# A change to a kernel

A Trainium2 kernel in raw Bass. Each change is traced through the code before it is run; then its result is given, and at the end why.

## The inputs

The reference program's inputs, by name, type and shape:

~~~text
L0_attn_x: float32 [16, 256, 128]
L0_attn_Wq: float32 [128, 128]
L0_attn_bq: float32 [128]
L0_attn_Wk: float32 [128, 128]
L0_attn_bk: float32 [128]
L0_attn_Wv: float32 [128, 128]
L0_attn_bv: float32 [128]
L0_attn_Wo: float32 [128, 128]
L0_attn_bo: float32 [128]
L0_ffn_gate_w: float32 [32, 128]
L0_ffn_gate_bias: float32 [32]
L0_ffn_expert_gate: float32 [32, 64, 128]
L0_ffn_expert_up: float32 [32, 64, 128]
L0_ffn_expert_down: float32 [32, 128, 64]
L0_ffn_shared_gate: float32 [128, 128]
L0_ffn_shared_up: float32 [128, 128]
L0_ffn_shared_down: float32 [128, 128]
~~~

## The kernel

This version passes the check below. Parts that the changes do not touch are left out, as marked.

~~~python
import concourse.bass as bass
from concourse import mybir
from contextlib import ExitStack
TOKENS, DIM = 4096, 128
SEQ, HEADS, HEAD_DIM = 256, 16, 8
EXPERTS, INTER = 32, 64
EXPERT_GROUPS, TOP_K, TOP_GROUPS = 4, 8, 2
ROUTED_SCALING = 2.5
LN_EPS = 1e-5
GROUP = 512
GROUPS = TOKENS // GROUP
TILES = GROUP // 128
SEQS = GROUP // SEQ
CHUNK = 64
CHUNKS = SEQ // CHUNK
QUADS = HEADS // 4
BLOCKS = EXPERTS * INTER // 128 + 1
ROUTED = BLOCKS - 1
PIECES = 4
PIECE = ROUTED // PIECES
SLOTS = BLOCKS
HEAD_SLOTS = 5
LAG = 3
POOL_LOWS = (9, 10, 11)
VECTOR_LOWS = BLOCKS - len(POOL_LOWS)
CONST_COLS = {"ident": 128, "block": 128, "tri": 64, "ones": 16, "lower": 16, "head": 4}
def attention_moe_kernel(nc, xT_d, x_d, attn_w_d, attn_cols_d, bo_d, gate_bias_d,
                         up_d, down_d, const_d, out_d):
    F32, F32R = mybir.dt.float32, mybir.dt.float32r
    ALU = mybir.AluOpType
    ACT = mybir.ActivationFunctionType
    AX = mybir.AxisListType
    ctx = ExitStack()
    with ctx:
        def sb(name, shape, dt=F32):
            return ctx.enter_context(nc.sbuf_tensor(name, shape, dt))
        def sem(name):
            return ctx.enter_context(nc.semaphore(name))
        const = sb("const", [128, sum(CONST_COLS.values())])
        at, views = 0, {}
        for name, n in CONST_COLS.items():
            views[name] = const[:, at:at + n]
            at += n
        ident, block_mask, tri = views["ident"], views["block"], views["tri"]
        head_ones, lower, in_quad = views["ones"], views["lower"], views["head"]
        attn_w = sb("attn_w", [128, 4 * DIM + EXPERTS])
        wqT, wkT, wvT, woT = (attn_w[:, i * DIM:(i + 1) * DIM] for i in range(4))
        gate_wT = attn_w[:, 4 * DIM:4 * DIM + EXPERTS]
        attn_cols = sb("attn_cols", [128, 3])
        row_bias = sb("row_bias", [128, DIM])
        gate_bias = sb("gate_bias", [128, EXPERTS])
        bv_wide = sb("bv_wide", [128, 128])
        gate_hi = sb("gate_hi", [128, BLOCKS * 128], F32R)
        gate_lo = sb("gate_lo", [128, BLOCKS * 128], F32R)
        up_hi = sb("up_hi", [128, BLOCKS * 128], F32R)
        up_lo = sb("up_lo", [128, BLOCKS * 128], F32R)
        down_hi = sb("down_hi", [128, BLOCKS * 128], F32R)
        down_lo = sb("down_lo", [128, BLOCKS * 128], F32R)
        neg_half = sb("neg_half", [128, TILES])
        NC = SEQS * CHUNKS
        xT = sb("xT", [128, NC, 2, CHUNK])
        xT_once = xT[:, :, 0, :]
        qT, kT = sb("qT", [128, GROUP]), sb("kT", [128, GROUP])
        k_sum = sb("k_sum", [128, GROUP])
        q_heads = sb("q_heads", [128, 4, GROUP])
        v_pair = sb("v_pair", [128, SEQS * CHUNKS * QUADS, 4, 16])
        k_twice = sb("k_twice", [128, SEQS, CHUNKS - 1, 128])
        kv_blocks = sb("kv_blocks", [128, SEQS, CHUNKS - 1, 128])
        probs = sb("probs", [128, SEQS, QUADS, CHUNKS, 2, CHUNK])
        inv_den = sb("inv_den", [128, TILES * HEADS])
        inv_wide = sb("inv_wide", [128, TILES * HEADS, HEAD_DIM])
        inv_denT = sb("inv_denT", [128, GROUP])
        attnT = sb("attnT", [128, GROUP])
        x_tok = sb("x_tok", [128, TILES, DIM])
        resid = sb("resid", [128, TILES, DIM])
        stats = sb("stats", [128, TILES, 6])
        mean_var = sb("mean_var", [128, TILES, 2])
        var1, rstd1 = sb("var1", [128, TILES]), sb("rstd1", [128, TILES])
        x1 = [sb(f"x1_{u}", [128, TILES, DIM]) for u in range(2)]
        x1T = sb("x1T", [128, GROUP])
        x1_hi = [sb(f"x1_hi{u}", [128, GROUP], F32R) for u in range(2)]
        x1_lo = [sb(f"x1_lo{u}", [128, GROUP], F32R) for u in range(2)]
        NE = TILES * EXPERTS
        NG = TILES * EXPERT_GROUPS
# ... lines 85 to 104 left out
        var2, rstd2 = sb("var2", [128, TILES]), sb("rstd2", [128, TILES])
        out_sb = sb("out_sb", [128, TILES, DIM])
        gate_raw = weight_wide[:, :, :].rearrange("p b t -> p (b t)")[:, 0:BLOCKS * 128]
        up_raw = sb("up_raw", [128, BLOCKS * 128])[:, :]
        down_raw = sb("down_raw", [128, BLOCKS * 128])[:, :]
        weight_d = nc.dram_tensor("weight_d", (2, EXPERTS, GROUP), F32).ap()
        banks = [ctx.enter_context(nc.psum_tensor(f"bank{i}", [128, 512], F32)) for i in range(8)]
        up_banks = banks[0:3]
        y_bank = banks[3]
        mid_banks = banks[4:6]
        work_bank = banks[6]
        o_bank = banks[7]
        seq_banks = (o_bank, work_bank)
        apart, const_loaded, zeroed, w_attn_loaded = (sem(n) for n in ("apart", "const_loaded", "zeroed", "w_attn_loaded"))
        gate_loaded, up_loaded, down_loaded, gate_split, up_split, down_split, setup_chain = (
            sem(n) for n in ("gate_loaded", "up_loaded", "down_loaded", "gate_split", "up_split", "down_split", "setup_chain"))
        bias_mm, bias_done, xT_loaded, q_proj = (sem(n) for n in ("bias_mm", "bias_done", "xT_loaded", "q_proj"))
        q_exp, k_proj, k_exp, q_masked = (sem(n) for n in ("q_exp", "k_proj", "k_exp", "q_masked"))
        v_proj, v_copied, kT_turned = (sem(n) for n in ("v_proj", "v_copied", "kT_turned"))
        kT_copied, kv_ready, kv_copied, k_scanned = (sem(n) for n in ("kT_copied", "kv_ready", "kv_copied", "k_scanned"))
        qk_sum_done, scores_ready, probs_done, o_ready = (sem(n) for n in ("qk_sum_done", "scores_ready", "probs_done", "o_ready"))
        den_ready, inv_done, inv_widened, inv_turned = (sem(n) for n in ("den_ready", "inv_done", "inv_widened", "inv_turned"))
        inv_copied, attn_done, proj_ready, x_tok_loaded = (sem(n) for n in ("inv_copied", "attn_done", "proj_ready", "x_tok_loaded"))
        x_bias_done, resid_done, ln_chain, var1_done = (sem(n) for n in ("x_bias_done", "resid_done", "ln_chain", "var1_done"))
        rstd1_done, x1_done, x1_turned, x1T_copied = (sem(n) for n in ("rstd1_done", "x1_done", "x1_turned", "x1T_copied"))
        x1_hi_done, x1_lo_done, gate_ready, gate_exp = (sem(n) for n in ("x1_hi_done", "x1_lo_done", "gate_ready", "gate_exp"))
        route_chain, weight_done, weight_turned, weightT_copied = (sem(n) for n in ("route_chain", "weight_done", "weight_turned", "weightT_copied"))
        weight_written, g_ready, u_ready, silu_done = (sem(n) for n in ("weight_written", "g_ready", "u_ready", "silu_done"))
        gated_done, hidden_done, down_done, y_copied = (sem(n) for n in ("gated_done", "hidden_done", "down_done", "y_copied"))
        hidden_hi_done, hidden_lo_done, pool_lo_done = (sem(n) for n in ("hidden_hi_done", "hidden_lo_done", "pool_lo_done"))
        y_turned, resid2_done, ln2_chain, var2_done = (sem(n) for n in ("y_turned", "resid2_done", "ln2_chain", "var2_done"))
        rstd2_done, out_done, out_stored = (sem(n) for n in ("rstd2_done", "out_done", "out_stored"))
        wide_loaded = [sem(f"wide_loaded{p}") for p in range(PIECES)]
        def reached(count):
            return max(count, 0) if isinstance(count, int) else count
        def vector_lows(n):
            return n + 1 - sum(i <= n for i in POOL_LOWS)
        def schedule(slot, eng):
            def run(slots, g, u, **what):
                for n in slots:
                    slot(n, g, u, **what)
            every, head, rest = range(SLOTS), range(HEAD_SLOTS), range(HEAD_SLOTS, SLOTS)
            run(every, -2, 0, ffn=False, mid=False, front=True, tail=False)
            run(every, -1, 1, ffn=False, mid=True, front=True, tail=False)
            run(head, 0, 0, ffn=True, mid=True, front=True, tail=False)
            for g in range(GROUPS - 2):
                u = g % 2
                run(rest, g, u, ffn=True, mid=True, front=True, tail=False)
                run(head, g + 1, 1 - u, ffn=True, mid=True, front=True, tail=True)
            last = GROUPS - 1
            run(rest, last - 1, 0, ffn=True, mid=True, front=False, tail=False)
            run(head, last, 1, ffn=True, mid=False, front=False, tail=True)
            run(rest, last, 1, ffn=True, mid=False, front=False, tail=False)
            run(head, last + 1, 0, ffn=False, mid=False, front=False, tail=True)
        block = ctx.enter_context(nc.Block())
        @block.sync
        def _(sp):
            sp.dma_start(attn_w[:, :], attn_w_d).then_inc(w_attn_loaded, 16)
            sp.dma_start(attn_cols[:, :], attn_cols_d).then_inc(w_attn_loaded, 16)
            def address(value):
                return value if isinstance(value, int) else sp.snap(value)
            def slot(n, g, u, ffn, mid, front, tail):
                m, f = g + 1, g + 2
                if front and n == 5:
                    at = address(f * (2 * GROUP))
                    sp.wait_ge(v_proj, reached(SEQS * f))
                    sp.sem_inc(apart, 1)
                    sp.dma_start(xT[:, :, :, :].rearrange("p c j t -> p (c j t)"), xT_d[:, bass.ds(at, 2 * GROUP)]
                                 ).then_inc(xT_loaded, 16)
                if mid and n == 0:
                    at = address(m * GROUP)
                    sp.wait_ge(x_bias_done, reached(m))
                    sp.sem_inc(apart, 1)
                    sp.dma_start(x_tok[:, :, :], x_d[bass.ds(at, GROUP), :].rearrange("(a p) c -> p a c", p=128)
                                 ).then_inc(x_tok_loaded, 16)
                if isinstance(g, int) and g == -2 and n == 5:
                    sp.dma_start(const[:, :], const_d).then_inc(const_loaded, 16)
                    sp.dma_start(row_bias[:, :], bo_d.partition_broadcast(128)).then_inc(const_loaded, 16)
                    sp.dma_start(gate_bias[:, :], gate_bias_d.partition_broadcast(128)).then_inc(const_loaded, 16)
                    sp.dma_start(gate_raw, up_d[:, 0:BLOCKS * 128]).then_inc(gate_loaded, 16)
                    sp.dma_start(up_raw, up_d[:, BLOCKS * 128:2 * BLOCKS * 128]).then_inc(up_loaded, 16)
                    sp.dma_start(down_raw, down_d).then_inc(down_loaded, 16)
                if tail and n == 4:
                    t = g - 1
                    at = address(t * GROUP)
                    sp.wait_ge(out_done, reached(t + 1))
                    sp.sem_inc(apart, 1)
                    sp.dma_start(out_d[bass.ds(at, GROUP), :].rearrange("(a p) c -> p a c", p=128),
                                 out_sb[:, :, :]).then_inc(out_stored, 16)
                if ffn and n in (5, 9):
                    load_wide(2 + (n - 5) // 4, g, u)
                if mid and n == 14:
                    for p in range(PIECES):
                        sp.wait_ge(wide_loaded[p], reached(32 * m))
                        sp.sem_inc(apart, 1)
                    sp.wait_ge(weightT_copied, reached(m + 1))
                    sp.sem_inc(apart, 1)
                    sp.dma_start(weight_d[1 - u], weightT[:, :]).then_inc(weight_written, 16)
                if mid and n == 16:
                    for p in range(2):
                        load_wide(p, m, 1 - u)
# ... lines 206 to 221 left out
        def _(pe):
            def mm(out, lhsT, rhs, start=True, stop=True, **k):
                return nc.tensor.matmul(out, lhsT, rhs, start=start, stop=stop, **k)
            pe.wait_ge(w_attn_loaded, 32)
            pe.wait_ge(setup_chain, 1)
            mm(mid_banks[0][:, 0:DIM], bv_wide[:, :], woT).then_inc(bias_mm, 1)
            def up(n, g, u):
                if n == 0:
# ... lines 230 to 235 left out
                for k, hi, lo, ready in ((2 * n, gate_hi, gate_lo, g_ready), (2 * n + 1, up_hi, up_lo, u_ready)):
# ... lines 237 to 248 left out
                    mm(out, hi[:, cols], x1_lo[u][:, :], start=False, stop=False)
                    mm(out, lo[:, cols], x1_hi[u][:, :], start=False).then_inc(ready, 1)
            def down(n, g):
                if n in POOL_LOWS:
# ... lines 253 to 262 left out
                mm(y_bank[:, :], down_lo[:, cols], hidden_hi[h][:, :], start=False, stop=n == BLOCKS - 1
                   ).then_inc(down_done, 1)
            def scores(m, pair):
                b, q = divmod(2 * pair, QUADS)
                if pair == 0:
                    if isinstance(m, int) and m == 0:
                        pe.wait_ge(bias_done, 1)
                    pe.wait_ge(k_exp, reached(m + 1))
                    pe.wait_ge(q_masked, reached(m + 1))
                    pe.wait_ge(gate_exp, reached(m))
                    pe.wait_ge(weightT_copied, reached(m))
                else:
                    pe.wait_ge(probs_done, reached(SEQS * QUADS * m + 2 * pair))
                for c in range(CHUNKS):
                    t = slice(b * SEQ + c * CHUNK, b * SEQ + (c + 1) * CHUNK)
                    for half in range(2):
                        for i in range(2):
                            rows = slice(32 * (q + i), 32 * (q + i) + 32)
                            last = mm(mid_banks[i][64 * half:64 * half + 64, 128 * c:128 * c + 128],
                                      kT[rows, t], q_heads[rows, half:4:2, t])
                            if c == CHUNKS - 1 and half == 1:
                                last.then_inc(scores_ready, 1)
            def between_chunks(m, b):
                if b == 0:
                    pe.wait_ge(k_exp, reached(m + 1))
                    pe.wait_ge(q_exp, reached(m + 1))
                    pe.wait_ge(kv_copied, reached(SEQS * (m + 1)))
                for c in range(CHUNKS - 1):
                    t = slice(b * SEQ + (c + 1) * CHUNK, (b + 1) * SEQ)
                    mm(o_bank[:, t], kv_blocks[:, b, c, :], qT[:, t], start=c == 0, stop=False,
                       skip_group_check=True)
            def within_chunks(m, b):
                pe.wait_ge(probs_done, reached(SEQS * QUADS * m + QUADS * (b + 1)))
                for c in range(CHUNKS):
                    t = slice(b * SEQ + c * CHUNK, b * SEQ + (c + 1) * CHUNK)
                    for pair in range(2):
                        for q in range(QUADS):
                            v = v_pair[:, (b * CHUNKS + c) * QUADS + q, 2 * pair:2 * pair + 2, :]
                            last = mm(o_bank[32 * q:32 * q + 32, t], v, probs[:, b, q, c, pair, :],
                                      start=False, stop=pair == 1, skip_group_check=True)
                if b == SEQS - 1:
                    last.then_inc(o_ready, 1)
            def slot(n, g, u, ffn, mid, front, tail):
                m, f = g + 1, g + 2
                if tail and n == 0:
                    down(BLOCKS - LAG, g - 1)
                if ffn:
# ... lines 310 to 312 left out
                if mid and n == 10:
                    pe.wait_ge(x1T_copied, reached(m + 1))
                    pe.wait_ge(resid_done, reached(m + 1))
                    for i in range(TILES):
                        last = mm(mid_banks[0][:, EXPERTS * i:EXPERTS * (i + 1)],
                                  x1T[:, 128 * i:128 * i + 128], gate_wT)
                    last.then_inc(gate_ready, 1)
                if ffn and n >= LAG:
                    down(n - LAG, g)
                if tail and n == 3:
                    t = g - 1
                    pe.wait_ge(kv_copied, reached(SEQS * min(t + 3, GROUPS) if isinstance(t, int) else SEQS * (t + 3)))
                    pe.wait_ge(y_copied, reached(t + 1))
                    for i in range(TILES):
# ... lines 327 to 335 left out
                if mid and n == 2:
                    between_chunks(m, 1)
                    pe.wait_ge(qk_sum_done, reached(m + 1))
                    pe.wait_ge(probs_done, reached(SEQS * QUADS * m + 7))
                    for i in range(TILES):
                        last = mm(mid_banks[0][:, HEADS * i:HEADS * i + HEADS],
# ... lines 342 to 345 left out
                if mid and n == 4:
                    pe.wait_ge(inv_widened, reached(m + 1))
                    pe.wait_ge(probs_done, reached(SEQS * QUADS * (m + 1)))
                    for i in range(TILES):
                        wide = inv_wide[:, HEADS * i:HEADS * (i + 1), :].rearrange("p h d -> p (h d)")
                        last = nc.tensor.transpose(mid_banks[1][:, 128 * i:128 * i + 128], wide, ident)
                    last.then_inc(inv_turned, 1)
                if mid and n == 6:
                    pe.wait_ge(attn_done, reached(m + 1))
                    for i in range(TILES):
                        last = mm(mid_banks[0][:, 128 * i:128 * i + 128], attnT[:, 128 * i:128 * i + 128], woT)
                    last.then_inc(proj_ready, 1)
                if mid and n == 9:
                    pe.wait_ge(x1_done, reached(m + 1))
                    pe.wait_ge(inv_copied, reached(m + 1))
                    for i in range(TILES):
                        last = nc.tensor.transpose(mid_banks[1][:, 128 * i:128 * i + 128],
                                                   x1[1 - u][:, i, :], ident)
                    last.then_inc(x1_turned, 1)
                if front and n == 10:
                    pe.wait_ge(attn_done, reached(f))
                    pe.wait_ge(xT_loaded, reached(16 * (f + 1)))
                    mm(o_bank[:, :], wkT, xT_once).then_inc(k_proj, 1)
                    pe.wait_ge(resid2_done, reached(f - 1))
                    pe.wait_ge(kv_copied, reached(SEQS * f))
                    mm(work_bank[:, :], wqT, xT_once).then_inc(q_proj, 1)
                if front and n == 11:
                    for b in range(SEQS):
                        if b == 0:
                            pe.wait_ge(k_exp, reached(f + 1))
                        else:
                            pe.wait_ge(q_exp, reached(f + 1))
                        for c in range(CHUNKS):
                            x = xT[:, b * CHUNKS + c, :, :].rearrange("p j t -> p (j t)")
                            last = mm(seq_banks[b][:, 128 * c:128 * c + 128], x, wvT)
                        last.then_inc(v_proj, 1)
                if front and n == 13:
                    if isinstance(g, int) and g == -2:
                        pe.wait_ge(const_loaded, 48)
                    for b in range(SEQS):
                        pe.wait_ge(v_copied, reached(SEQS * f + b + 1))
                        pe.sem_inc(apart, 1)
                        for c in range(CHUNKS - 1):
                            k = kT[:, b * SEQ + c * CHUNK:b * SEQ + (c + 1) * CHUNK]
                            last = nc.tensor.transpose(seq_banks[b][0:CHUNK, 128 * c:128 * c + 128], k, ident)
                        last.then_inc(kT_turned, 1)
                if mid and n == 14:
                    pe.wait_ge(weight_done, reached(m + 1))
                    pe.wait_ge(x1_hi_done, reached(m + 1))
                    for i in range(TILES):
                        last = nc.tensor.transpose(mid_banks[1][0:EXPERTS, 128 * i:128 * i + 128],
                                                   weight[:, EXPERTS * i:EXPERTS * (i + 1)], ident)
                    last.then_inc(weight_turned, 1)
                if front and n == 15:
                    for b in range(SEQS):
                        pe.wait_ge(kT_copied, reached(SEQS * f + b + 1))
                        for c in range(CHUNKS - 1):
                            first = (b * CHUNKS + c) * QUADS
                            last = mm(seq_banks[b][:, 128 * c:128 * c + 128], k_twice[:, b, c, :],
                                      v_pair[:, first:first + QUADS, 0:4:3, :])
                        last.then_inc(kv_ready, 1)
                if front and n >= 15:
                    scores(f, n - 15)
            schedule(slot, pe)
        @block.scalar
        def _(act):
            act.wait_ge(w_attn_loaded, 32)
            def high_part(n, g):
                if n == 0:
                    act.wait_ge(gated_done, reached(BLOCKS * g + 1))
                else:
                    act.wait_ge(hidden_done, reached(ROUTED * g + n))
                act.wait_ge(down_done, reached(BLOCKS * g + (n - 2 if n >= 3 else {0: -1, 1: 0, 2: -2}[n])))
                nc.scalar.activation(hidden_hi[n % 3][:, :], units[n % 3][:, :], ACT.Copy
                                     ).then_inc(hidden_hi_done, 1)
            def slot(n, g, u, ffn, mid, front, tail):
                m, f = g + 1, g + 2
                if tail and n == 3:
                    t = g - 1
                    act.wait_ge(down_done, reached(BLOCKS * (t + 1)))
                    act.wait_ge(y_turned, reached(t))
                    nc.scalar.activation(yT[:, :], y_bank[:, :], ACT.Copy).then_inc(y_copied, 1)
                if ffn:
                    act.wait_ge(g_ready, reached(BLOCKS * g + n + 1))
# ... lines 430 to 437 left out
                if mid and n == 4:
                    act.wait_ge(inv_turned, reached(m + 1))
                    act.wait_ge(attn_done, reached(m))
                    nc.scalar.activation(inv_denT[:, :], mid_banks[1][:, :], ACT.Copy).then_inc(inv_copied, 1)
                if mid and n == 9:
                    act.wait_ge(x1_turned, reached(m + 1))
                    act.wait_ge(gate_ready, reached(m))
                    act.wait_ge(x1_lo_done, reached(m))
                    nc.scalar.activation(x1T[:, :], mid_banks[1][:, :], ACT.Copy).then_inc(x1T_copied, 1)
                    act.wait_ge(u_ready, reached(BLOCKS * (m - 1) + 1))
                    nc.scalar.activation(x1_hi[1 - u][:, :], mid_banks[1][:, :], ACT.Copy
# ... lines 449 to 454 left out
                if front and n == 10:
                    act.wait_ge(k_proj, reached(f + 1))
                    act.wait_ge(o_ready, reached(f))
                    act.wait_ge(kT_turned, reached(SEQS * f))
                    act.wait_ge(k_scanned, reached(SEQS * f))
                    nc.scalar.activation(kT[:, :], o_bank[:, :], ACT.Exp, bias=attn_cols[:, 1:2]).then_inc(k_exp, 1)
                    act.wait_ge(q_proj, reached(f + 1))
                    act.wait_ge(qk_sum_done, reached(f))
                    nc.scalar.activation(qT[:, :], work_bank[:, :], ACT.Exp, bias=attn_cols[:, 0:1]
                                         ).then_inc(q_exp, 1)
                if front and n in (11, 12):
                    b = n - 11
                    act.wait_ge(v_proj, reached(SEQS * f + b + 1))
                    if b == 0:
                        act.wait_ge(zeroed, 1)
                        act.wait_ge(kv_ready, reached(SEQS * f))
                    first = b * CHUNKS * QUADS
                    for half in range(2):
                        rows, dims = slice(64 * half, 64 * half + 64), slice(HEAD_DIM * half, HEAD_DIM * (half + 1))
                        last = nc.scalar.activation(
                            v_pair[rows, first:first + CHUNKS * QUADS, 0:4:3, dims],
                            seq_banks[b][rows, :].rearrange("p (a j d) -> p a j d", j=2, d=16)[:, :, :, dims], ACT.Copy)
                    last.then_inc(v_copied, 1)
                if front and n in (12, 13):
                    if n == 12:
                        act.wait_ge(q_exp, reached(f + 1))
                        act.wait_ge(const_loaded, 48)
                    for j in (2 * (n - 12), 2 * (n - 12) + 1):
                        last = nc.scalar.activation(q_heads[:, j, :], qT[:, :], ACT.Copy, scale=in_quad[:, j:j + 1])
                    if n == 13:
                        last.then_inc(q_masked, 1)
                if front and n == 13:
                    for b in range(SEQS):
                        act.wait_ge(kT_turned, reached(SEQS * f + b + 1))
                        for half in range(2):
                            last = nc.scalar.activation(
                                k_twice[64 * half:64 * half + 64, b, :, :].rearrange("p c t -> p (c t)"),
                                seq_banks[b][0:CHUNK, 0:128 * (CHUNKS - 1)], ACT.Copy)
                        last.then_inc(kT_copied, 1)
                if mid and n == 14:
                    act.wait_ge(weight_turned, reached(m + 1))
                    act.wait_ge(weight_written, reached(16 * m))
                    nc.scalar.activation(weightT[:, :], mid_banks[1][0:EXPERTS, :], ACT.Copy
                                         ).then_inc(weightT_copied, 1)
                if tail and n == 0:
                    high_part(BLOCKS - 1, g - 1)
                if ffn and n >= 1:
                    high_part(n - 1, g)
                if isinstance(g, int) and g == -2 and n == 14:
                    act.wait_ge(gate_loaded, 16)
                    nc.scalar.activation(gate_hi[:, :], gate_raw, ACT.Copy).then_inc(gate_split, 1)
                if isinstance(g, int) and g == -2 and n == 15:
                    act.wait_ge(up_loaded, 16)
                    nc.scalar.activation(up_hi[:, :], up_raw, ACT.Copy).then_inc(up_split, 1)
                if isinstance(g, int) and g == -1 and n == 2:
                    act.wait_ge(down_loaded, 16)
                    nc.scalar.activation(down_hi[:, :], down_raw, ACT.Copy).then_inc(down_split, 1)
            schedule(slot, act)
        @block.vector
        def _(dve):
            V = nc.vector
            dve.wait_ge(w_attn_loaded, 32)
            V.tensor_copy(bv_wide[:, :], attn_cols[:, 2:3].to_broadcast([128, 128])).then_inc(setup_chain, 1)
            V.memset(neg_half[:, :], -0.5).then_inc(setup_chain, 1)
            dve.sem_inc(resid2_done, 1)
# ... lines 520 to 523 left out
            def low_part(n, g):
                dve.wait_ge(hidden_hi_done, reached(BLOCKS * g + n + 1))
                V.tensor_tensor(hidden_lo[n % 3][:, :], units[n % 3][:, :],
                                hidden_hi[n % 3][:, :].bitcast(F32), ALU.subtract).then_inc(hidden_lo_done, 1)
            def masked_probs(m, pair):
                for i in (2 * pair, 2 * pair + 1):
                    b, q = divmod(i, QUADS)
                    dve.wait_ge(scores_ready, reached(SEQS * QUADS * m + i + 1))
                    if i == 0:
                        dve.wait_ge(o_ready, reached(m))
                    V.tensor_tensor(probs[:, b, q, :, :, :].rearrange("p c j s -> p (c j) s"),
                                    mid_banks[i % 2][:, :].rearrange("p (c s) -> p c s", s=CHUNK),
                                    tri.unsqueeze(1).to_broadcast([128, 2 * CHUNKS, CHUNK]), ALU.mult
                                    ).then_inc(probs_done, 1)
            NORM_LINKS = 2
            def norm_stats(rows, st, mv, var, chain, base, done):
                for i in range(TILES):
                    last = V.bn_stats(st[:, i, :], rows[:, i, :])
                last.then_inc(chain, 1)
                dve.wait_ge(chain, reached(base + 1))
                dve.sem_inc(apart, 1)
                for i in range(TILES):
                    last = V.bn_aggr(mv[:, i, :], st[:, i, :])
                last.then_inc(chain, 1)
                dve.wait_ge(chain, reached(base + NORM_LINKS))
                V.tensor_scalar(var[:, :], mv[:, :, 1], LN_EPS, None, ALU.add).then_inc(done, 1)
            def normalise(dst, rows, mv, rstd, done):
                for i in range(TILES):
                    last = V.tensor_scalar(dst[:, i, :], rows[:, i, :], mv[:, i, 0:1], rstd[:, i:i + 1],
                                           ALU.subtract, ALU.mult)
                last.then_inc(done, 1)
            ROUTE_LINKS = 15
            def by_tile(a):
                return a[:, :].rearrange("p (a e) -> p a e", a=TILES)
            def by_group(a):
                return a[:, :].rearrange("p (k e) -> p k e", k=NG)
            def linked(ins, m, number):
                ins.then_inc(route_chain, 1)
                dve.wait_ge(route_chain, reached(ROUTE_LINKS * m + number))
                dve.sem_inc(apart, 1)
            def expert_scores(m):
                dve.wait_ge(gate_exp, reached(m + 1))
                linked(V.tensor_scalar(exp_neg[:, :], exp_neg[:, :], 1.0, None, ALU.add), m, 1)
                linked(V.reciprocal(score[:, :], exp_neg[:, :]), m, 2)
                linked(V.tensor_tensor(by_tile(choice), by_tile(score),
                                       gate_bias[:, :].unsqueeze(1).to_broadcast([128, TILES, EXPERTS]), ALU.add), m, 3)
            def group_tops(m):
                for k in range(NG):
                    last = V.max(top_of_group[:, k, :], by_group(choice)[:, k, :])
                linked(last, m, 4)
# ... lines 574 to 608 left out
            def slot(n, g, u, ffn, mid, front, tail):
# ... lines 610 to 627 left out
                if mid and n == 3:
# ... lines 629 to 632 left out
                    V.tensor_copy(inv_wide[:, :, :], inv_den[:, :].unsqueeze(2).to_broadcast(
                        [128, TILES * HEADS, HEAD_DIM])).then_inc(inv_widened, 1)
                if tail and n == 4:
                    t = g - 1
                    dve.wait_ge(rstd2_done, reached(t + 1))
                    normalise(out_sb, out_sb, mean_var2, rstd2, out_done)
                if mid and n == 5:
                    dve.wait_ge(o_ready, reached(m + 1))
                    dve.wait_ge(inv_copied, reached(m + 1))
                    dve.wait_ge(proj_ready, reached(m))
                    V.tensor_tensor(attnT[:, :], o_bank[:, :], inv_denT[:, :], ALU.mult).then_inc(attn_done, 1)
                if mid and n == 6:
                    dve.wait_ge(proj_ready, reached(m + 1))
# ... lines 646 to 655 left out
                    normalise(x1[1 - u], resid, mean_var, rstd1, x1_done)
                if front and n == 11:
                    dve.wait_ge(k_exp, reached(f + 1))
                    dve.wait_ge(den_ready, reached(f))
                    for b in range(SEQS):
                        k = kT[:, b * SEQ:(b + 1) * SEQ]
                        V.tensor_tensor_scan(k_sum[:, b * SEQ:(b + 1) * SEQ], k, k, 0.0, ALU.add, ALU.bypass
                                             ).then_inc(k_scanned, 1)
                if front and n == 15:
                    for b in range(SEQS):
                        dve.wait_ge(kv_ready, reached(SEQS * f + b + 1))
                        if b == 0:
                            dve.wait_ge(o_ready, reached(f))
                        V.tensor_tensor(kv_blocks[:, b, :, :],
                                        seq_banks[b][:, 0:128 * (CHUNKS - 1)].rearrange("p (c d) -> p c d", d=128),
                                        block_mask.unsqueeze(1).to_broadcast([128, CHUNKS - 1, 128]), ALU.mult
                                        ).then_inc(kv_copied, 1)
                if front and n >= 15:
                    masked_probs(f, n - 15)
                if mid and n == 10:
                    expert_scores(m)
                    group_tops(m)
                if mid and n == 11:
                    masked_experts(m)
                if mid and n == 12:
                    expert_weights(m)
# ... lines 682 to 687 left out
        def _(pool):
            G = nc.gpsimd
            G.memset(v_pair[:, :, :, :], 0.0).then_inc(zeroed, 1)
            def slot(n, g, u, ffn, mid, front, tail):
                m, f = g + 1, g + 2
                if ffn and n >= 1:
                    if (n - 1) % PIECE == 0:
                        pool.wait_ge(wide_loaded[(n - 1) // PIECE], reached(32 * (g + 1)))
                    pool.wait_ge(gated_done, reached(BLOCKS * g + n + 1))
                    G.tensor_tensor(units[n % 3][:, :], units[n % 3][:, :],
                                    weight_wide[:, (n - 1) % (2 * PIECE), :], ALU.mult
                                    ).then_inc(hidden_done, 1)
                if mid and n == 3:
                    pool.wait_ge(x_tok_loaded, reached(16 * (m + 1)))
                    pool.wait_ge(x1_done, reached(m))
                    pool.wait_ge(bias_done, 1)
                    G.tensor_tensor(resid[:, :, :], x_tok[:, :, :],
                                    row_bias[:, :].unsqueeze(1).to_broadcast([128, TILES, DIM]), ALU.add
                                    ).then_inc(x_bias_done, 1)
                if tail and n == 3:
                    t = g - 1
                    pool.wait_ge(var2_done, reached(t + 1))
                    pool.wait_ge(out_done, reached(t))
                    G.tensor_tensor(rstd2[:, :], var2[:, :], neg_half[:, :], ALU.pow).then_inc(rstd2_done, 1)
                if mid and n == 6:
                    pool.wait_ge(setup_chain, 2)
                    pool.wait_ge(var1_done, reached(m + 1))
                    pool.wait_ge(x1_done, reached(m))
                    G.tensor_tensor(rstd1[:, :], var1[:, :], neg_half[:, :], ALU.pow).then_inc(rstd1_done, 1)
                if mid and n == 9:
                    pool.wait_ge(x1T_copied, reached(m + 1))
                    pool.wait_ge(x1_hi_done, reached(m + 1))
                    pool.wait_ge(u_ready, reached(BLOCKS * (m - 1) + 1))
                    G.tensor_tensor(x1_lo[1 - u][:, :], x1T[:, :], x1_hi[1 - u][:, :].bitcast(F32), ALU.subtract
                                    ).then_inc(x1_lo_done, 1)
                if front and n == 12:
                    pool.wait_ge(k_scanned, reached(SEQS * (f + 1)))
                    pool.wait_ge(q_exp, reached(f + 1))
                    G.tensor_tensor(k_sum[:, :], k_sum[:, :], qT[:, :], ALU.mult).then_inc(qk_sum_done, 1)
                if ffn and n - 1 in POOL_LOWS:
                    pool.wait_ge(hidden_hi_done, reached(BLOCKS * g + n))
                    b = (n - 1) % 3
                    G.tensor_tensor(hidden_lo[b][:, :], units[b][:, :], hidden_hi[b][:, :].bitcast(F32), ALU.subtract
                                    ).then_inc(pool_lo_done, 1)
                if isinstance(g, int) and g == -2 and n == 14:
                    pool.wait_ge(gate_split, 1)
                    G.tensor_tensor(gate_lo[:, :], gate_raw, gate_hi[:, :].bitcast(F32), ALU.subtract
                                    ).then_inc(gate_split, 1)
                if isinstance(g, int) and g == -2 and n == 15:
                    pool.wait_ge(up_split, 1)
                    G.tensor_tensor(up_lo[:, :], up_raw, up_hi[:, :].bitcast(F32), ALU.subtract
                                    ).then_inc(up_split, 1)
                if isinstance(g, int) and g == -1 and n == 10:
                    pool.wait_ge(down_split, 1)
                    G.tensor_tensor(down_lo[:, :], down_raw, down_hi[:, :].bitcast(F32), ALU.subtract
                                    ).then_inc(down_split, 1)
            schedule(slot, pool)
def _constants():
# ... lines 746 to 748 left out
    parts = {
        "ident": p == np.arange(128)[None, :],
        "block": head == np.arange(128)[None, :] // HEAD_DIM,
        "tri": p % CHUNK <= np.arange(CHUNK)[None, :],
        "ones": head == np.arange(HEADS)[None, :],
        "lower": (np.arange(16)[None, :] % 4 < np.arange(16)[None, :] // 4) & (p >= 0),
        "head": head % 4 == np.arange(4)[None, :],
    }
    return np.concatenate([parts[n] for n in CONST_COLS], axis=1).astype(np.float32)
def kernel(**inputs):
    import numpy as np
    import concourse.bacc as bacc
    from concourse.bass_utils import run_bass_kernel_spmd
    a = {k: np.asarray(v) for k, v in inputs.items()}
    x = a["L0_attn_x"].reshape(TOKENS, DIM)
    def up_layout(routed, shared):
        return np.concatenate([shared, routed.reshape(EXPERTS * INTER, DIM)], axis=0).T
    def down_layout(routed, shared):
        rows = np.concatenate([shared.T, routed.transpose(0, 2, 1).reshape(EXPERTS * INTER, DIM)], axis=0)
        return rows.reshape(BLOCKS, 128, DIM).transpose(1, 0, 2).reshape(128, BLOCKS * DIM)
    arrays = {
        "xT_in": np.repeat(x.T.reshape(DIM, TOKENS // CHUNK, 1, CHUNK), 2, axis=2).reshape(DIM, 2 * TOKENS),
        "x_in": x,
        "attn_w_in": np.concatenate([a["L0_attn_Wq"].T, a["L0_attn_Wk"].T, a["L0_attn_Wv"].T, a["L0_attn_Wo"].T,
                                     a["L0_ffn_gate_w"].T], axis=1),
        "attn_cols_in": np.stack([a["L0_attn_bq"], a["L0_attn_bk"], a["L0_attn_bv"]], axis=1),
        "bo_in": a["L0_attn_bo"],
        "gate_bias_in": a["L0_ffn_gate_bias"],
        "up_in": np.concatenate([up_layout(a["L0_ffn_expert_gate"], a["L0_ffn_shared_gate"]),
                                 up_layout(a["L0_ffn_expert_up"], a["L0_ffn_shared_up"])], axis=1),
        "down_in": down_layout(a["L0_ffn_expert_down"], a["L0_ffn_shared_down"]),
        "const_in": _constants(),
    }
    arrays = {k: np.ascontiguousarray(v) for k, v in arrays.items()}
    nc = bacc.Bacc("TRN2", target_bir_lowering=False, num_devices=1)
    F32 = mybir.dt.float32
    args = [nc.dram_tensor(k, v.shape, F32, kind="ExternalInput").ap() for k, v in arrays.items()]
    out = nc.dram_tensor("out_dram", (TOKENS, DIM), F32, kind="ExternalOutput").ap()
    attention_moe_kernel(nc, *args, out)
    r = run_bass_kernel_spmd(nc, [arrays], core_ids=[0])
    return r.results[0]["out_dram"].reshape(TOKENS // SEQ, SEQ, DIM)
~~~

## The check

Each version is built for the chip and then run in the instruction-level simulator with its race detector on. The run must end, and the outputs must be finite and agree with the reference within bounds. A version can fail by a data race, a semaphore race, a deadlock, NaN or inf, wrong values, a read of memory that it has not written, or a refusal by the build. The simulator fills memory that was never written with NaN and refuses most reads of bytes that still belong to an earlier tile. The race detector takes semaphore waits and drains, with what follows from them, as order. Queue order serves between TensorE's matmuls and transposes, except in the row-tile case below; on another engine it does not order a compute instruction's write after an earlier compute instruction's read, whatever the distance. It also counts as data races, when nothing orders them, two engines on one PSUM bank and 32-partition quadrant, reads included; two matmuls from different row tiles of one tiling mode into one bank and quadrant; and two Pool instructions in which different Q7 cores both read or both write the same 16 partitions, the cores being counted from each operand's start partition. A wait on an engine's compute instruction covers its earlier compute instructions. Most reads of SBUF or PSUM bytes last written under another tensor's name are refused, padding included.

## Change 1, to the kernel above

~~~diff
--- before.py
+++ after.py
@@ -57,14 +57,13 @@
         down_hi = sb("down_hi", [128, BLOCKS * 128], F32R)
         down_lo = sb("down_lo", [128, BLOCKS * 128], F32R)
         neg_half = sb("neg_half", [128, TILES])
-        NC = SEQS * CHUNKS
-        xT = sb("xT", [128, NC, 2, CHUNK])
-        xT_once = xT[:, :, 0, :]
+        xT = sb("xT", [128, GROUP])
         qT, kT = sb("qT", [128, GROUP]), sb("kT", [128, GROUP])
         k_sum = sb("k_sum", [128, GROUP])
         q_heads = sb("q_heads", [128, 4, GROUP])
         v_pair = sb("v_pair", [128, SEQS * CHUNKS * QUADS, 4, 16])
-        k_twice = sb("k_twice", [128, SEQS, CHUNKS - 1, 128])
+        v_tok = sb("v_tok", [128, TILES, DIM])
+        k_tok = sb("k_tok", [128, TILES, DIM])
         kv_blocks = sb("kv_blocks", [128, SEQS, CHUNKS - 1, 128])
         probs = sb("probs", [128, SEQS, QUADS, CHUNKS, 2, CHUNK])
         inv_den = sb("inv_den", [128, TILES * HEADS])
@@ -120,7 +119,7 @@
             sem(n) for n in ("gate_loaded", "up_loaded", "down_loaded", "gate_split", "up_split", "down_split", "setup_chain"))
         bias_mm, bias_done, xT_loaded, q_proj = (sem(n) for n in ("bias_mm", "bias_done", "xT_loaded", "q_proj"))
         q_exp, k_proj, k_exp, q_masked = (sem(n) for n in ("q_exp", "k_proj", "k_exp", "q_masked"))
-        v_proj, v_copied, kT_turned = (sem(n) for n in ("v_proj", "v_copied", "kT_turned"))
+        v_proj, v_copied, v_spread, kT_turned = (sem(n) for n in ("v_proj", "v_copied", "v_spread", "kT_turned"))
         kT_copied, kv_ready, kv_copied, k_scanned = (sem(n) for n in ("kT_copied", "kv_ready", "kv_copied", "k_scanned"))
         qk_sum_done, scores_ready, probs_done, o_ready = (sem(n) for n in ("qk_sum_done", "scores_ready", "probs_done", "o_ready"))
         den_ready, inv_done, inv_widened, inv_turned = (sem(n) for n in ("den_ready", "inv_done", "inv_widened", "inv_turned"))
@@ -166,11 +165,10 @@
             def slot(n, g, u, ffn, mid, front, tail):
                 m, f = g + 1, g + 2
                 if front and n == 5:
-                    at = address(f * (2 * GROUP))
+                    at = address(f * GROUP)
                     sp.wait_ge(v_proj, reached(SEQS * f))
                     sp.sem_inc(apart, 1)
-                    sp.dma_start(xT[:, :, :, :].rearrange("p c j t -> p (c j t)"), xT_d[:, bass.ds(at, 2 * GROUP)]
-                                 ).then_inc(xT_loaded, 16)
+                    sp.dma_start(xT[:, :], xT_d[:, bass.ds(at, GROUP)]).then_inc(xT_loaded, 16)
                 if mid and n == 0:
                     at = address(m * GROUP)
                     sp.wait_ge(x_bias_done, reached(m))
@@ -293,11 +291,12 @@
                        skip_group_check=True)
             def within_chunks(m, b):
                 pe.wait_ge(probs_done, reached(SEQS * QUADS * m + QUADS * (b + 1)))
+                pe.wait_ge(v_spread, reached(SEQS * m + b + 1))
                 for c in range(CHUNKS):
                     t = slice(b * SEQ + c * CHUNK, b * SEQ + (c + 1) * CHUNK)
                     for pair in range(2):
                         for q in range(QUADS):
-                            v = v_pair[:, (b * CHUNKS + c) * QUADS + q, 2 * pair:2 * pair + 2, :]
+                            v = v_pair[:, (b * CHUNKS + 2 * (c % 2) + c // 2) * QUADS + q, 2 * pair:2 * pair + 2, :]
                             last = mm(o_bank[32 * q:32 * q + 32, t], v, probs[:, b, q, c, pair, :],
                                       start=False, stop=pair == 1, skip_group_check=True)
                 if b == SEQS - 1:
@@ -365,29 +364,27 @@
                 if front and n == 10:
                     pe.wait_ge(attn_done, reached(f))
                     pe.wait_ge(xT_loaded, reached(16 * (f + 1)))
-                    mm(o_bank[:, :], wkT, xT_once).then_inc(k_proj, 1)
+                    mm(o_bank[:, :], wkT, xT[:, :]).then_inc(k_proj, 1)
                     pe.wait_ge(resid2_done, reached(f - 1))
                     pe.wait_ge(kv_copied, reached(SEQS * f))
-                    mm(work_bank[:, :], wqT, xT_once).then_inc(q_proj, 1)
+                    mm(work_bank[:, :], wqT, xT[:, :]).then_inc(q_proj, 1)
                 if front and n == 11:
                     for b in range(SEQS):
                         if b == 0:
                             pe.wait_ge(k_exp, reached(f + 1))
                         else:
                             pe.wait_ge(q_exp, reached(f + 1))
-                        for c in range(CHUNKS):
-                            x = xT[:, b * CHUNKS + c, :, :].rearrange("p j t -> p (j t)")
-                            last = mm(seq_banks[b][:, 128 * c:128 * c + 128], x, wvT)
+                        for i in range(2):
+                            t = slice(SEQ * b + 128 * i, SEQ * b + 128 * i + 128)
+                            last = mm(seq_banks[b][:, 128 * i:128 * i + 128], xT[:, t], wvT)
                         last.then_inc(v_proj, 1)
                 if front and n == 13:
                     if isinstance(g, int) and g == -2:
                         pe.wait_ge(const_loaded, 48)
                     for b in range(SEQS):
-                        pe.wait_ge(v_copied, reached(SEQS * f + b + 1))
-                        pe.sem_inc(apart, 1)
-                        for c in range(CHUNKS - 1):
-                            k = kT[:, b * SEQ + c * CHUNK:b * SEQ + (c + 1) * CHUNK]
-                            last = nc.tensor.transpose(seq_banks[b][0:CHUNK, 128 * c:128 * c + 128], k, ident)
+                        for i in range(2):
+                            t = slice(SEQ * b + 128 * i, SEQ * b + 128 * i + 128)
+                            last = nc.tensor.transpose(seq_banks[b][:, SEQ + 128 * i:SEQ + 128 * i + 128], kT[:, t], ident)
                         last.then_inc(kT_turned, 1)
                 if mid and n == 14:
                     pe.wait_ge(weight_done, reached(m + 1))
@@ -397,13 +394,13 @@
                                                    weight[:, EXPERTS * i:EXPERTS * (i + 1)], ident)
                     last.then_inc(weight_turned, 1)
                 if front and n == 15:
-                    for b in range(SEQS):
-                        pe.wait_ge(kT_copied, reached(SEQS * f + b + 1))
-                        for c in range(CHUNKS - 1):
-                            first = (b * CHUNKS + c) * QUADS
-                            last = mm(seq_banks[b][:, 128 * c:128 * c + 128], k_twice[:, b, c, :],
-                                      v_pair[:, first:first + QUADS, 0:4:3, :])
-                        last.then_inc(kv_ready, 1)
+                    pe.wait_ge(v_copied, reached(SEQS * (f + 1)))
+                    pe.wait_ge(kT_copied, reached(SEQS * (f + 1)))
+                    for b, c in ((0, 0), (1, 1), (1, 0), (0, 1), (0, 2), (1, 2)):
+                        rows, i = slice(64 * (c % 2), 64 * (c % 2) + 64), 2 * b + c // 2
+                        last = mm(seq_banks[b][:, 128 * c:128 * c + 128], k_tok[rows, i, :], v_tok[rows, i, :])
+                        if c == 2:
+                            last.then_inc(kv_ready, 1)
                 if front and n >= 15:
                     scores(f, n - 15)
             schedule(slot, pe)
@@ -466,15 +463,21 @@
                     b = n - 11
                     act.wait_ge(v_proj, reached(SEQS * f + b + 1))
                     if b == 0:
+                        act.wait_ge(kv_ready, reached(SEQS * f))
+                    nc.scalar.activation(v_tok[:, 2 * b:2 * b + 2, :].rearrange("p i c -> p (i c)"),
+                                         seq_banks[b][:, 0:SEQ], ACT.Copy).then_inc(v_copied, 1)
+                    if b == 0:
                         act.wait_ge(zeroed, 1)
-                        act.wait_ge(kv_ready, reached(SEQS * f))
-                    first = b * CHUNKS * QUADS
+                        act.wait_ge(o_ready, reached(f))
                     for half in range(2):
-                        rows, dims = slice(64 * half, 64 * half + 64), slice(HEAD_DIM * half, HEAD_DIM * (half + 1))
-                        last = nc.scalar.activation(
-                            v_pair[rows, first:first + CHUNKS * QUADS, 0:4:3, dims],
-                            seq_banks[b][rows, :].rearrange("p (a j d) -> p a j d", j=2, d=16)[:, :, :, dims], ACT.Copy)
-                    last.then_inc(v_copied, 1)
+                        for odd in range(2):
+                            rows, dims = slice(64 * half, 64 * half + 64), slice(HEAD_DIM * half, HEAD_DIM * (half + 1))
+                            first = (b * CHUNKS + 2 * odd) * QUADS
+                            last = nc.scalar.activation(
+                                v_pair[rows, first:first + 2 * QUADS, 0:4:3, dims],
+                                seq_banks[b][64 * odd:64 * odd + 64, 0:SEQ].rearrange(
+                                    "p (a j d) -> p a j d", j=2, d=16)[:, :, :, dims], ACT.Copy)
+                    last.then_inc(v_spread, 1)
                 if front and n in (12, 13):
                     if n == 12:
                         act.wait_ge(q_exp, reached(f + 1))
@@ -486,11 +489,8 @@
                 if front and n == 13:
                     for b in range(SEQS):
                         act.wait_ge(kT_turned, reached(SEQS * f + b + 1))
-                        for half in range(2):
-                            last = nc.scalar.activation(
-                                k_twice[64 * half:64 * half + 64, b, :, :].rearrange("p c t -> p (c t)"),
-                                seq_banks[b][0:CHUNK, 0:128 * (CHUNKS - 1)], ACT.Copy)
-                        last.then_inc(kT_copied, 1)
+                        nc.scalar.activation(k_tok[:, 2 * b:2 * b + 2, :].rearrange("p i c -> p (i c)"),
+                                             seq_banks[b][:, SEQ:2 * SEQ], ACT.Copy).then_inc(kT_copied, 1)
                 if mid and n == 14:
                     act.wait_ge(weight_turned, reached(m + 1))
                     act.wait_ge(weight_written, reached(16 * m))
@@ -767,7 +767,7 @@
         rows = np.concatenate([shared.T, routed.transpose(0, 2, 1).reshape(EXPERTS * INTER, DIM)], axis=0)
         return rows.reshape(BLOCKS, 128, DIM).transpose(1, 0, 2).reshape(128, BLOCKS * DIM)
     arrays = {
-        "xT_in": np.repeat(x.T.reshape(DIM, TOKENS // CHUNK, 1, CHUNK), 2, axis=2).reshape(DIM, 2 * TOKENS),
+        "xT_in": x.T,
         "x_in": x,
         "attn_w_in": np.concatenate([a["L0_attn_Wq"].T, a["L0_attn_Wk"].T, a["L0_attn_Wv"].T, a["L0_attn_Wo"].T,
                                      a["L0_ffn_gate_w"].T], axis=1),
~~~

### Trace

**Step 1: the diff, in order.**
- Buffers: `xT` becomes [128, 512]. `xT_once` and `k_twice` go. `v_tok` and `k_tok`, each [128, 4, 128], are added.
- Semaphores: `v_spread` is added.
- sync, slot 5: the `xT` load takes 512 columns at `f * GROUP`.
- `within_chunks`: waits `v_spread`, and the `v_pair` index becomes `2 * (c % 2) + c // 2`.
- PE n=10: the operand is `xT[:, :]`.
- PE n=11: two 128-token matmuls per sequence into columns 0:256 of `seq_banks[b]`.
- PE n=13: the `v_copied` wait is removed, and two 128x128 transposes go into columns 256:512 of the same bank.
- PE n=15: waits for `v_copied` and `kT_copied`, then six K=64 matmuls into `seq_banks`.
- ACT n=11, 12: one copy to `v_tok` (`v_copied`), then four copies to `v_pair` (`v_spread`).
- ACT n=13: one copy per sequence from columns 256:512 to `k_tok`.
- Host: `xT_in` is `x.T`.

**Step 2: the xT load.**
Is the shape consistent? `xT_d` is now [128, 4096]. At f=0 the slice is 0:512, at f=3 it is 1536:2048, and at f=7 it is 3584:4096, all in bounds. The overwrite waits `v_proj >= 2f`. That is the last reader of the previous group, since the n=10 matmuls precede n=11 on TensorE. Fine.

**Step 3: v layout.**
`v_proj` matmul i puts tokens 128i..128i+127 of sequence b on partitions 0..127. Chunk c=2i+odd is then on partitions 64·odd..64·odd+63, columns 128i... The spread for `odd` starts at entry `(4b + 2*odd)*4` and covers 8 entries: i=0 takes the first four and i=1 the next four. So chunk c is at block 4b + 2(c%2) + c//2. For c=0,1,2,3 the blocks are 0,2,1,3, which is what `within_chunks` reads. Both `half` values copy the same tokens to rows 0:64 and 64:128. The values agree. Each instruction's input and output have 64 partitions, starting at 0 or 64, and the output is SBUF. The zeros between come from the Pool memset, under `zeroed`.

**Step 4: reuse of v_tok, v_pair and k_tok.**
`v_tok` is overwritten after `kv_ready >= 2f`, the last matmuls reading it. `v_pair` is overwritten after `o_ready >= f`, the last matmul of `within_chunks` in the previous group. `k_tok` is overwritten after `kT_turned >= 2f+1`, and those transposes follow the previous group's kv matmuls on PE. MATMULs complete in program order by the Trainium skill's TensorE page. The `kv_ready` wait taken earlier on ACT also closes this directly. No fault here.

**Step 5: the bank at n=11 to n=13, first trip g=-2, f=0.**
On PE, n=11 for b=0 waits `k_exp >= 1`, writes `o_bank[:, 0:256]` and raises `v_proj` to 1. For b=1 it waits `q_exp >= 1`, writes `work_bank[:, 0:256]` and raises `v_proj` to 2.

On ACT, n=11 waits `v_proj >= 1` and then `kv_ready >= 0`. It reads `seq_banks[0][:, 0:SEQ]`, that is `o_bank` on all four quadrants, for `v_tok`. After `zeroed` it reads `o_bank` four more times for `v_pair`.

What holds PE from writing `o_bank` again meanwhile? During this trip `ffn` and `mid` are False, so PE has nothing at n=12. At n=13 it has `pe.wait_ge(const_loaded, 48)` and then `nc.tensor.transpose(seq_banks[b][:, SEQ + 128 * i:...], kT[:, t], ident)` with b=0. The wait on `v_copied` that stood before these transposes is gone.

**Step 6: does `const_loaded` order it indirectly?**
Its three DMAs are issued by sync at g=-2, n=5, after the `xT` load. The waits before them on sync are at value 0. None depends on an ACT read of `o_bank`. The `k_exp` and `q_exp` waits cover ACT instructions at n=10, which come before the reads in question. So no chain runs from the ACT copies at n=11 to the PE transposes at n=13.

The columns differ (0:256 read, 256:512 written), but `o_bank` is one 2 KiB bank and both sides use all 128 partitions. The Trainium skill's PSUM page states that a TensorE write and a ScalarE read of one bank and quadrant collide even at disjoint columns. The check counts such a pair as a data race when unordered.

For b=1 it is the same: ACT at n=12 reads `work_bank[:, 0:256]` after `v_proj >= 2`, and PE transposes into `work_bank[:, 256:512]` without a wait on it.

**Step 7: later trips.**
At f=3 the ffn work stands between slots 11 and 13, including lines not printed. These may delay PE, but the f=0 trip already has the unordered pair with only printed lines involved.

**Step 8: kv matmuls at n=15.**
`v_copied >= 2(f+1)` and `kT_copied >= 2(f+1)` precede the writes. The second is raised at ACT n=13, after the spreads, so the ACT reads of both banks are covered.

Do the six matmuls order among themselves? The operands have K=64, on rows 0:64 for even c and 64:128 for c=1. In issue order: (0,0) row tile 0 to `o_bank`; (1,1) row tile 64 to `work_bank`; (1,0) row tile 0 to `work_bank`; (0,1) row tile 64 to `o_bank`; (0,2) row tile 0 to `o_bank`; (1,2) row tile 0 to `work_bank`.

The pair (1,1), (1,0) is adjacent, in different row tiles, both M=128 into `work_bank` on all quadrants, with no wait between. The same holds for (0,0) against (0,1), and for (0,1) against (0,2). Alternating banks separates only the first two. Queue order does not serve across row tiles, so this is a second data race.

**Step 9: kv counts.**
`kv_ready` is raised at (0,2) and (1,2), twice per group, as DVE expects with `SEQS * f + b + 1`. Nothing stalls. Space falls by 512 columns of `xT` and 768 of `k_twice`, and grows by 1024, so the net is smaller.

**Step 10: weighing.**
Layout, counts and reuse hold. The first fault met is at f=0: PE transposes into `o_bank` with no order against the ACT reads that `v_proj` released. The row-tile pairs at n=15 follow. Neither depends on unseen lines. No deadlock or wrong shape comes earlier. The forecast is a data race on a PSUM bank.

Verdict before the run: it fails with a data race (chance of passing: 3 in 100).

### Result

The version failed with a data race.

~~~text
PsumBankConflict: PSUM bank conflict (core 0): Activation READ(bank7) and the earlier PE WRITE(bank7) both use PSUM bank 7, partitions 0-31, and nothing orders them: the earlier instruction is PE instruction #9 and engine Activation is only synchronized with PE instructions through #5.
Prior Instruction I-440 :  PE Matmult out=[dt.float32@bank7_set+384:[[512, 128], [1, 128]]] in=[dt.float32@const_set:[[356, 128], [1, 128]], dt.float32@kT_set+128:[[512, 128], [1, 128]]] start_tensor_calc=True stop_tensor_calc=True is_transpose=True tile_size=(128, 128) tile_position=(0, 0)  update:S[kT_turned]++1
Current Instruction I-3804 : ACT Activation wait:S[kv_ready]>=0 out=[dt.float32@v_tok_set:[[512, 128], [1, 256]]] in=[dt.float32@bank7_set:[[512, 128], [1, 256]], 0, 1, 0] func=ActivationFunctionType.Copy  update:S[v_copied]++1
~~~

## Trying a fix

Steps 5 and 6 found this: bank7 is `o_bank`, I-440 the b=0, i=1 transpose at column 384, I-3804 the `v_tok` copy. The transposes must await `v_spread`, since `v_copied` precedes the last four bank reads. Step 8's row-tile pairs need a completion wait too.

~~~diff
--- before.py
+++ after.py
@@ -121,4 +121,5 @@
         q_exp, k_proj, k_exp, q_masked = (sem(n) for n in ("q_exp", "k_proj", "k_exp", "q_masked"))
         v_proj, v_copied, v_spread, kT_turned = (sem(n) for n in ("v_proj", "v_copied", "v_spread", "kT_turned"))
+        kv_halved = sem("kv_halved")
         kT_copied, kv_ready, kv_copied, k_scanned = (sem(n) for n in ("kT_copied", "kv_ready", "kv_copied", "k_scanned"))
         qk_sum_done, scores_ready, probs_done, o_ready = (sem(n) for n in ("qk_sum_done", "scores_ready", "probs_done", "o_ready"))
@@ -383,4 +384,6 @@
                         pe.wait_ge(const_loaded, 48)
                     for b in range(SEQS):
+                        pe.wait_ge(v_spread, reached(SEQS * f + b + 1))
+                        pe.sem_inc(apart, 1)
                         for i in range(2):
                             t = slice(SEQ * b + 128 * i, SEQ * b + 128 * i + 128)
@@ -397,8 +400,13 @@
                     pe.wait_ge(v_copied, reached(SEQS * (f + 1)))
                     pe.wait_ge(kT_copied, reached(SEQS * (f + 1)))
-                    for b, c in ((0, 0), (1, 1), (1, 0), (0, 1), (0, 2), (1, 2)):
+                    for b, c in ((0, 0), (0, 2), (1, 1), (0, 1), (1, 0), (1, 2)):
+                        if (b, c) == (0, 1):
+                            pe.wait_ge(kv_halved, reached(f + 1))
+                            pe.sem_inc(apart, 1)
                         rows, i = slice(64 * (c % 2), 64 * (c % 2) + 64), 2 * b + c // 2
                         last = mm(seq_banks[b][:, 128 * c:128 * c + 128], k_tok[rows, i, :], v_tok[rows, i, :])
-                        if c == 2:
+                        if (b, c) == (1, 1):
+                            last.then_inc(kv_halved, 1)
+                        if (b, c) in ((0, 1), (1, 2)):
                             last.then_inc(kv_ready, 1)
                 if front and n >= 15:
~~~

`v_spread` covers all five ACT reads of the `v_proj` results in each bank before its transposes. One wait per group parts the six matmuls, so each bank sees one row tile on either side of it. `kv_ready` still rises twice, after the last matmul of each bank. The new waits ask only for work released earlier, so a deadlock is unlikely. The remaining risk is a fault in left-out lines or a refused 64-row operand. Chance of passing: 85 in 100.

The patched version passed the check.

The run confirms the two waits together; the row-tile hunk was not tested alone, and the patched version was not run on a chip. It cures the fault. It gives up overlap of the transposes with the `v_pair` copies, and of some n=15 matmuls. "must await `v_spread`" is too strong: `q_masked`, raised after those reads, would serve. The `v_spread` wait in `within_chunks` is redundant and could go. It was so before the patch, because the `kT_copied` wait of PE at n=15 already covers the spreads.

## Why change 1 failed

Between two engines, order in PSUM is owed per bank and quadrant, whatever the columns, by the check's rule. Before the change, `v_copied` came after the last ACT read of the `v_proj` results in the bank, and the transposes waited for it. The change drops that wait, and in the first trip nothing else orders the transposes after those reads.

The second rule concerns row tiles: queue order does not order two matmuls from different row tiles of one tiling mode into one bank and quadrant. Before the change, the n=15 matmuls used all 128 rows, so queue order served.

A chip is exposed too: the Trainium skill's PSUM page reports `PSUM_COLLISION`, status 1004 and wrong read data when a TensorE write and a ScalarE read overlap. Whether they overlap in time here is not run.

The trace in hindsight. The forecast of the trace was right. Steps 5 and 6 decided it. The message names the b=0 pair; the run stopped before showing the b=1 pair.

Step 8 has one false sentence: "Alternating banks separates only the first two." It also separates (1,0) in `work_bank` from (0,1) in `o_bank`, which use different row tiles.

Its second fault stands by the check's row-tile rule, though no run showed it. The patched version does not have it: (0,0), (0,2) and (1,1) come first, and a wait for their completion stands before (0,1), (1,0) and (1,2), so neither bank changes row tile without that wait. Step 7 names unprinted lines but rests nothing on them.

To carry over. When a wait is dropped because a TensorE write moved to other columns, check every ScalarE or VectorE access, read or write, to that whole PSUM bank in the quadrants that the write touches, and check that some chain of waits still orders each one before or after the write.
